# A change to a kernel

A Trainium2 kernel in raw Bass. Each change is traced through the code before it is run; then its result is given, and at the end why.

## The inputs

From the reference program:

~~~python
kernel_name = 'mk_pixart_seq_d4_seqx_r8_5ee1e1'
~~~

The reference program's inputs, by name, type and shape:

~~~text
x: float32 [16, 128, 128]
cond_1024: float32 [16, 128]
ctx_1024: float32 [16, 77, 128]
mask_BxS2_bf1: bool [16, 77]
mask_SxS_bk0: bool [128, 128]
L0_xcond_W_mod: float32 [128, 768]
L0_xcond_b_mod: float32 [768]
L0_xcond_W_qkv: float32 [128, 384]
L0_xcond_b_qkv: float32 [384]
L0_xcond_W_proj: float32 [128, 128]
L0_xcond_b_proj: float32 [128]
L0_xcond_W_qc: float32 [128, 128]
L0_xcond_b_qc: float32 [128]
L0_xcond_W_kvc: float32 [128, 256]
L0_xcond_b_kvc: float32 [256]
L0_xcond_W_cproj: float32 [128, 128]
L0_xcond_b_cproj: float32 [128]
L0_xcond_W_mlp1: float32 [128, 512]
L0_xcond_b_mlp1: float32 [512]
L0_xcond_W_mlp2: float32 [512, 128]
L0_xcond_b_mlp2: float32 [128]
L1_xcond_adaln_w: float32 [128, 768]
L1_xcond_adaln_b: float32 [768]
L1_xcond_qkv_w: float32 [128, 384]
L1_xcond_qkv_b: float32 [384]
L1_xcond_sa_proj_w: float32 [128, 128]
L1_xcond_sa_proj_b: float32 [128]
L1_xcond_q_w: float32 [128, 128]
L1_xcond_q_b: float32 [128]
L1_xcond_kv_w: float32 [128, 256]
L1_xcond_kv_b: float32 [256]
L1_xcond_ca_proj_w: float32 [128, 128]
L1_xcond_ca_proj_b: float32 [128]
L1_xcond_fc1_w: float32 [128, 512]
L1_xcond_fc1_b: float32 [512]
L1_xcond_fc2_w: float32 [512, 128]
L1_xcond_fc2_b: float32 [128]
L2_xcond_ln1_w: float32 [256, 128]
L2_xcond_ln1_b: float32 [256]
L2_xcond_ln2_w: float32 [256, 128]
L2_xcond_ln2_b: float32 [256]
L2_xcond_ln3_w: float32 [256, 128]
L2_xcond_ln3_b: float32 [256]
L2_xcond_qkv_w: float32 [384, 128]
L2_xcond_sa_out_w: float32 [128, 128]
L2_xcond_q_w: float32 [128, 128]
L2_xcond_k_w: float32 [128, 128]
L2_xcond_v_w: float32 [128, 128]
L2_xcond_ca_out_w: float32 [128, 128]
L2_xcond_ffn_w1: float32 [512, 128]
L2_xcond_ffn_b1: float32 [512]
L2_xcond_ffn_w2: float32 [128, 512]
L2_xcond_ffn_b2: float32 [128]
L3_xcond_adaLN_W: float32 [128, 1152]
L3_xcond_adaLN_b: float32 [1152]
L3_xcond_norm1_w: float32 [128]
L3_xcond_qkv_W: float32 [128, 384]
L3_xcond_attn_out_W: float32 [128, 128]
L3_xcond_normc_w: float32 [128]
L3_xcond_cq_W: float32 [128, 128]
L3_xcond_ck_W: float32 [128, 128]
L3_xcond_cv_W: float32 [128, 128]
L3_xcond_co_W: float32 [128, 128]
L3_xcond_norm2_w: float32 [128]
L3_xcond_mlp_W1: float32 [128, 512]
L3_xcond_mlp_b1: float32 [512]
L3_xcond_mlp_W2: float32 [512, 128]
L3_xcond_mlp_b2: float32 [128]
~~~

## The kernel

This version passes the check below. Parts that the changes do not touch are left out, as marked.

~~~python
from contextlib import ExitStack
import numpy as np
import concourse.bass as bass
from concourse import mybir
ALU = mybir.AluOpType
ACT = mybir.ActivationFunctionType
AX = mybir.AxisListType
F32 = mybir.dt.float32
BF16 = mybir.dt.bfloat16
U8 = mybir.dt.uint8
B, N, D = 16, 128, 128
H, HD = 16, 8
C = 77
FF = 512
NC = FF // D
GB = 2
GROUPS = B // GB
TOK = GB * N
HG = 4
NHG = H // HG
PARTS = 3
STACK = (3, 2, 1)
LOADS = 32 * len(STACK)
VT, VW = 6, 32
ONE_AT = 24
TILE_HEADS = [[0, 1, 2], [3, 4, 5], [6, 7, 8], [9, 10, 11], [12, 13], [14, 15]]
OUT_HEADS = [TILE_HEADS[t][k] for k in range(3) for t in range(4)] + [12, 14, 13, 15]
SCALE = float(HD) ** -0.5
BIG = 3.3895313892515355e38
SELF, CROSS, MLP = range(3)
def phase(kind, layer, **more):
    p = dict(kind=kind, layer=layer, mod=None, gate=None, bias=None, qk=None, rope=None, mask=False, eps=0,
             gelu=None)
    p.update(more)
    return p
PHASES = [
# ... lines 37 to 49 left out
NMOD, NGATE, NBIAS, NLAYER, NROPE = 10, 7, 8, 4, 3
NEXT = dict(unit=0, att=0, mlp=0, rope=0, gated=0, cross=0)
for p_ in PHASES:
    p_.update({k + "0": v for k, v in NEXT.items()})
    NEXT["unit"] += GROUPS
    NEXT["att"] += GROUPS * (p_["kind"] != MLP)
    NEXT["mlp"] += GROUPS * (p_["kind"] == MLP)
    NEXT["rope"] += GROUPS * (p_["rope"] is not None)
    NEXT["gated"] += GROUPS * (p_["gate"] is not None)
    NEXT["cross"] += GROUPS * (p_["kind"] == CROSS)
class Unit:
    def __init__(self, p, i, parity):
        self.p, self.i, self.par = p, i, parity
        self.kind, self.layer = p["kind"], p["layer"]
        self.T = N if self.kind == SELF else C
        self.attends = self.kind != MLP
    def n(self, sort="unit"):
        return self.p[sort + "0"] + self.i
    def seq(self, b=0):
        return GB * self.i + b
def static(n):
    if 0 <= n < GROUPS * len(PHASES):
        return Unit(PHASES[n // GROUPS], n % GROUPS, n % 2)
    return None
class Rows:
    def __init__(self, n, i, parity):
        self.number, self.i, self.par = n, i, parity
    def n(self):
        return self.number
    def seq(self, b=0):
        return GB * self.i + b
def alone(unit, n):
    last = n + 3 < GROUPS * len(PHASES)
    unit(*[static(m) for m in (n - 1, n, n + 1, n + 2)], Rows(n + 3, (n + 3) % GROUPS, (n + 3) % 2) if last else None)
def run(eng, unit):
    for k, p in enumerate(PHASES):
        first = GROUPS * k
        if p is PHASES[-1]:
            for n in range(first, first + GROUPS + 1):
                alone(unit, n)
            return
        alone(unit, first)
        alone(unit, first + 1)
        with eng.Fori(1, GROUPS // 2 - 1) as pair:
            for odd in range(2):
                third = pair * 2 + (odd + 3)
                unit(*[Unit(p, pair * 2 + (odd + m), (odd + m) % 2) for m in (-1, 0, 1, 2)],
                     Rows(third + first, third % GROUPS if odd else third, (odd + 3) % 2))
        alone(unit, first + GROUPS - 2)
        alone(unit, first + GROUPS - 1)
VC = VT * VW
WQ, WK, WV, WO, CQ, CK, CV, CO, W1, W2, WEND = np.cumsum([0, D, D, VC, D, D, D, VC, D, FF, FF]).tolist()
def build(nc, x, cond_t, ctx_tok, ctx_t, w, wrot, modw, modb, gatew, gateb, normw, colb, rowb, rowv, mlpb,
          smask, cmask, cmask_t, ident, identb, jmask4, sel, ropec, ropes, out):
    with ExitStack() as ctx:
        def sb(name, shape, dt=F32):
            return ctx.enter_context(nc.sbuf_tensor(name, shape, dt))
        X = sb("X", [N, B, D])
        W = sb("W", [D, NLAYER, WEND])
        WR = sb("WR", [D, NROPE, 2, D])
        SCL = sb("SCL", [D, NMOD, B])
        SHF = sb("SHF", [D, NMOD, B])
        CTXT = sb("CTXT", [D, B * C])
        CTXN = sb("CTXN", [D, B * C])
        COLB = sb("COLB", [D, 8])
        ROWB = sb("ROWB", [N, NBIAS, D])
        ROWV = sb("ROWV", [N, 8, VC])
        MLPB = sb("MLPB", [D, NLAYER, NC])
        ID = sb("ID", [N, N])
        IDB = sb("IDB", [N, N], BF16)
        J4 = sb("J4", [N, HG])
        SEL = sb("SEL", [N, GB * NHG, N], BF16)
        RC = sb("RC", [D, NROPE, 2 * TOK])
        RS = sb("RS", [D, NROPE, 2 * TOK])
        SM = sb("SM", [N, N], BF16)
        CM = sb("CM", [N, B, C], BF16)
        CMT = sb("CMT", [C, B])
        ONE = sb("ONE", [N, N], BF16)
        NHALF = sb("NHALF", [N, B])
        EPS = sb("EPS", [N, len(PHASES) * GROUPS * GB])
        LSC = sb("LSC", [D, len(PHASES), B])
        LSH = sb("LSH", [D, len(PHASES), B])
        XN = sb("XN", [N, GB, D])
        ST = sb("STAT", [N, GB, 6])
        HOLD = sb("HOLD", [N, 1])
        HELD = sb("HELD", [N, 1])
        MV = sb("MV", [N, GB, 2])
        VE = sb("VE", [N, GB])
        RSTD = sb("RSTD", [N, GB])
        XNT = sb("XNT", [D, 2, TOK])
        GATE = sb("GATE", [N, 2, GB, D])
        CG = sb("CG", [D, 2, GB * C])
        CMG = sb("CMG", [N, 2, GB, C], BF16)
        CMTG = sb("CMTG", [C, 2, GB])
        WORK = sb("WORK", [D, 4, 2 * TOK])
        QKT, T1, T2, R1 = [WORK[:, k, :] for k in range(4)]
        PT = sb("PT", [D, PARTS, 2 * TOK], BF16)
        QH = sb("QH", [N, 2, H, TOK], BF16)
        KH = sb("KH", [N, 2, H * TOK], BF16)
        VX = sb("VX", [N, 2, GB, VC])
        VXC = sb("VXC", [N, 2, GB, VC])
        MX = sb("MX", [N, GB * H])
        MHL = sb("MHL", [N, 2, N // 2], BF16)
        MBD = sb("MBD", [N, 2, HG, N], BF16)
        PR = sb("PR", [N, GB, H * N])
        HT = sb("HT", [D, 2, NC, TOK])
        OSA = sb("OSA", [N, GB, 3 * N])
        OSB = sb("OSB", [N // 2, GB, 2 * N])
        RDEN = sb("RDEN", [N, H])
        OQ = sb("OQ", [N, GB, D])
        OT = sb("OT", [D, GB, N])
        YT = sb("YT", [N, 2, GB, D])
        CRAW = PR[:, 0, :].rearrange("p (b d) -> p b d", b=B)
        GATEW = HT[:, :, :, :].rearrange("p u c t -> p (u c t)")[:, 0:NGATE * D]
        G = WORK[0:B, :, :].rearrange("p a t -> p (a t)")[:, 0:2 * NGATE * D].rearrange("p (a c) -> p a c", a=2)
        MODW = sb("MODW", [D, 2, NMOD * D])
        CST = sb("CST", [C, B, 6])
        CMV = sb("CMV", [C, B, 2])
        CVE = sb("CVE", [C, 2, B])
        CS = sb("CS", [D, 2, B])
        CT = sb("CT", [D, 3, B])
        MODB = sb("MODB", [D, 2 * NMOD])
        NORMW = sb("NORMW", [D, 3])
        MU8 = sb("MU8", [N, N + B], U8)
        CM8 = sb("CM8", [1, B * C], U8)
        gate_dram = nc.dram_tensor("gate_rows", (B, NGATE * D), F32, kind="Internal").ap()
        q_dram = nc.dram_tensor("q_parts", (2, PARTS, D, TOK), BF16, kind="Internal").ap()
        ks_dram = nc.dram_tensor("k_parts", (2, PARTS, D, TOK), BF16, kind="Internal").ap()
        kc_dram = nc.dram_tensor("k_context_parts", (2, PARTS, D, GB * C), BF16, kind="Internal").ap()
        SC = ctx.enter_context(nc.psum_tensor("SC", [N, 4, 512], F32))
        POA = ctx.enter_context(nc.psum_tensor("POA", [N, 512], F32))
        POB = ctx.enter_context(nc.psum_tensor("POB", [N, 512], F32))
        TP = ctx.enter_context(nc.psum_tensor("TP", [N, 2, 512], F32))
        TR, PY = TP[:, 0, :], TP[:, 1, :]
        PYOT = PY[:, 2 * D:3 * D]
        PYM = PY[:, 3 * D:3 * D + N // 2].bitcast(BF16)
# ... lines 186 to 191 left out
        names = ("cond_in mods_in gatew_in small_in modb_in rows_in ctx_in ctxt_in const_in wrot_in gate_out gate_in out_done "
# ... lines 193 to 195 left out
                 "qk_psum v_psum rope_parts rotated part1 rest1 part2 part3 parts_out qk_in v_ready "
                 "s_psum mx_ready neg_hi neg_ready m_psum mbd_ready st_psum p_ready o_psum oa_ready ob_ready "
                 "tr_psum rden_ready oq_ready ot_psum ot_ready y_psum yt_ready gated x_ready h_psum h_ready").split()
        S = {k: ctx.enter_context(nc.semaphore("s_" + k)) for k in names}
        x_in = [ctx.enter_context(nc.semaphore(f"s_x_in{i}")) for i in range(4)]
        w_in = [ctx.enter_context(nc.semaphore(f"s_w_in{i}")) for i in range(NLAYER)]
        block = ctx.enter_context(nc.Block())
        NCONST, NSMALL = 6, 5
        per_bank = 512 // C
        CBANKS = [(lo, min(lo + per_bank, B)) for lo in range(0, B, per_bank)]
        def wait(eng, name, value):
            if not isinstance(value, int) or value > 0:
                eng.wait_ge(S[name], value)
        def wl(layer, at, width=D):
            return W[:, layer, at:at + width]
        def weights(u):
            return (WQ, WK, WV, WO) if u.kind == SELF else (CQ, CK, CV, CO)
        def width(u):
            return TOK + GB * u.T
        def k_dram(u):
            return ks_dram if u.kind == SELF else kc_dram
        @block.sync
        def _(sp):
# ... lines 219 to 229 left out
            sp.wait_ge(S["kh_zero"], 1)
            def ahead(*values):
                return [v if isinstance(v, int) else sp.to_reg(v) for v in values]
            def stack(u):
                a = u.n("att")
                loaded, split, left, used = ahead(LOADS * a, a + 1, 32 * (a + 1), 4 * (a - 1))
                wait(sp, "qk_in", loaded)
                wait(sp, "part3", split)
# ... lines 238 to 250 left out
            def gates(u):
                if u.p["gate"] is not None:
                    used, last = ahead(u.n() - 1 + GROUPS, 16 * u.n("gated"))
                    wait(sp, "x_ready", used)
                    wait(sp, "gate_in", last)
                    at = u.p["gate"] * D
                    sp.dma_start(GATE[:, u.par, :, :],
                                 gate_dram[bass.ds(u.seq(), GB), at:at + D].partition_broadcast(N))\
                      .then_inc(S["gate_in"], 16)
            def unit(prev, u, nxt, nxt2, rows):
                if nxt2 and nxt2.attends:
                    stack(nxt2)
                if nxt:
                    gates(nxt)
                if prev and prev.p is PHASES[-1]:
                    wait(sp, "x_ready", *ahead(prev.n() + 1 + GROUPS))
                    sp.dma_start(out[bass.ds(prev.seq(), GB)].rearrange("b t d -> t b d"),
                                 X[:, bass.ds(prev.seq(), GB), :]).then_inc(S["out_done"], 16)
# ... lines 269 to 278 left out
        def _(act):
# ... lines 280 to 300 left out
            def normed(u):
                wait(act, "xnt_psum", u.n() + 1)
                for b in range(GB):
                    row = bass.ds(GB * u.n() + b, 1)
                    act.activation(XNT[:, u.par, b * N:b * N + N], TR[:, b * N:b * N + N], ACT.Identity,
                                   bias=shifts[:, row], scale=scales[:, row]).then_inc(S["xnt_ready"], 1)
            def first_part(u):
                a, end = u.n("att"), width(u)
                wait(act, "parts_out", 32 * a)
                if u.p["rope"] is not None:
                    wait(act, "rotated", u.n("rope") + 1)
                    act.activation(PT[:, 0, 0:end], QKT[:, 0:end], ACT.Copy).then_inc(S["part1"], 1)
# ... lines 313 to 321 left out
            def second_part(u):
                a, end = u.n("att"), width(u)
                wait(act, "rest1", a + 1)
                act.activation(PT[:, 1, 0:end], R1[:, 0:end], ACT.Copy).then_inc(S["part2"], 1)
            def transposed(u, b):
                wait(act, "ot_psum", 2 * u.n("att") + b + 1)
                act.activation(OT[:, b, :], PYOT, ACT.Copy).then_inc(S["ot_ready"], 1)
            def probabilities(u, k):
                b, pr = divmod(k, 2)
                more = {}
                if u.p["mask"] and u.kind == CROSS:
                    more = dict(bias=CMTG[:, u.par, b:b + 1])
                wait(act, "st_psum", 4 * u.n("att") + k + 1)
                act.activation(PR[0:u.T, b, pr * 1024:pr * 1024 + 1024], SC[0:u.T, 2:4, :],
                               ACT.Exp, **more).then_inc(S["p_ready"], 1)
            def outputs(u, b):
                wait(act, "o_psum", 2 * u.n("att") + b + 1)
                act.activation(OSA[:, b, :], POA[:, 0:3 * N], ACT.Copy).then_inc(S["oa_ready"], 1)
            def hidden(u):
                f = ACT.Gelu if u.p["gelu"] == "erf" else ACT.Gelu_apprx_tanh
                for c in range(NC):
                    wait(act, "h_psum", NC * u.n("mlp") + c + 1)
                    act.activation(HT[:, u.par, c, :], SC[:, c, 0:TOK], f,
                                   bias=MLPB[:, u.layer, c:c + 1]).then_inc(S["h_ready"], 1)
            def unit(prev, u, nxt, nxt2, rows):
                late = prev and prev.attends
                now = u and u.attends
                soon = nxt and nxt.attends
                lone = nxt and not soon and now
                ahead = nxt2 and nxt2.attends
                if now:
                    if u.p["mask"] and u.kind == CROSS:
                        wait(act, "cm_ready", 2 * (u.i + 1))
                    probabilities(u, 0)
                if ahead:
                    first_part(nxt2)
                turned = ahead and nxt2.p["rope"] is not None
                if late and not turned:
                    transposed(prev, 0)
                if now:
                    probabilities(u, 1)
                if ahead:
                    second_part(nxt2)
                if late and turned:
                    transposed(prev, 0)
                if now:
                    probabilities(u, 2)
                if late:
                    transposed(prev, 1)
                if now:
                    outputs(u, 0)
                    probabilities(u, 3)
                if rows and not lone:
                    if nxt and not soon:
                        hidden(nxt)
                    normed(rows)
                if now:
                    outputs(u, 1)
                if lone or not rows:
                    if nxt and not soon:
                        hidden(nxt)
                    if rows:
# ... lines 384 to 390 left out
            for k, (lo, hi) in enumerate(CBANKS):
                act.wait_ge(S["ct_psum"], k + 1)
                act.activation(CTXN[:, C * lo:C * hi], SC[:, k, 0:C * (hi - lo)], ACT.Copy).then_inc(S["ct_ready"], 1)
            alone(unit, -1)
            run(act, unit)
        @block.gpsimd
        def _(pool):
            def hold():
                return pool.tensor_tensor(HELD[:, :], NHALF[:, 0:1], NHALF[:, 0:1], ALU.mult)
# ... lines 400 to 419 left out
            def moments(u):
                n = u.n()
                wait(pool, "ln_moments", n + 1)
                pool.tensor_tensor(VE[:, :], MV[:, :, 1], EPS[:, bass.ds(n * GB, GB)], ALU.add).then_inc(S["var_eps"], 1)
                wait(pool, "var_eps", n + 1)
                pool.tensor_tensor(RSTD[:, :], VE[:, :], NHALF[:, 0:GB], ALU.pow).then_inc(S["rstd_ready"], 1)
            def context(u):
                wait(pool, "v_psum", u.n("att"))
                hold()
                src = CTXN if u.layer == 0 else CTXT
                pool.tensor_copy(CG[:, u.par, :], src[:, bass.ds(C * u.seq(), GB * C)]).then_inc(S["cg_ready"], 1)
            def third_part(u):
                a, end = u.n("att"), width(u)
                wait(pool, "part2", a + 1)
                pool.tensor_tensor(PT[:, 2, 0:end], R1[:, 0:end], PT[:, 1, 0:end], ALU.subtract)\
                    .then_inc(S["part3"], 1)
            def masks(u):
                wait(pool, "p_ready", 4 * (u.n("att") - 1))
                hold()
                pool.tensor_copy(CMG[:, u.par, :, :], CM[:, bass.ds(u.seq(), GB), :]).then_inc(S["cm_ready"], 1)
                pool.tensor_copy(CMTG[:, u.par, :], CMT[:, bass.ds(u.seq(), GB)]).then_inc(S["cm_ready"], 1)
            def add(u):
                mine = bass.ds(u.seq(), GB)
                wait(pool, "yt_ready", u.n() + 1)
                if u.p["gate"] is not None:
                    wait(pool, "gate_in", 16 * (u.n("gated") + 1))
                    pool.tensor_tensor(YT[:, u.par, :, :], YT[:, u.par, :, :], GATE[:, u.par, :, :], ALU.mult)\
                        .then_inc(S["gated"], 1)
                    wait(pool, "gated", u.n("gated") + 1)
                pool.tensor_tensor(X[:, mine, :], X[:, mine, :], YT[:, u.par, :, :], ALU.add).then_inc(S["x_ready"], 1)
            def unit(prev, u, nxt, nxt2, rows):
                if nxt and nxt.kind == CROSS and nxt.p["mask"]:
                    masks(nxt)
                if rows:
                    moments(rows)
                if nxt2 and nxt2.attends:
                    third_part(nxt2)
                if nxt2 and nxt2.kind == CROSS:
                    context(nxt2)
                if prev:
                    add(prev)
# ... lines 461 to 481 left out
        def _(dve):
# ... lines 483 to 513 left out
            for n, p in enumerate(PHASES):
                if p["mod"] is not None:
                    if n and PHASES[n - 1]["mod"] is not None:
                        runs[-1][2] += 1
                    else:
# ... lines 519 to 522 left out
            def stats(u):
                n = u.n()
                wait(dve, "x_ready", n + 1)
                for b in range(GB):
                    ins = dve.bn_stats(ST[:, b, :], X[:, bass.ds(u.seq(b), 1), :])
                ins.then_inc(S["ln_stats"], 1)
                wait(dve, "ln_stats", n + 1)
                dve.tensor_copy(HOLD[:, :], ST[:, 0, 0:1])
                for b in range(GB):
                    ins = dve.bn_aggr(MV[:, b, :], ST[:, b, :])
                ins.then_inc(S["ln_moments"], 1)
            def normalise(u):
                n = u.n()
                wait(dve, "rstd_ready", n + 1)
                wait(dve, "xnt_psum", n)
                for b in range(GB):
                    ins = dve.tensor_scalar(XN[:, b, :], X[:, bass.ds(u.seq(b), 1), :], MV[:, b, 0:1],
                                            RSTD[:, b:b + 1], ALU.subtract, ALU.mult)
                ins.then_inc(S["xn_ready"], 1)
            def residual(u):
                n = u.n()
                wait(dve, "y_psum", n + 1)
                wait(dve, "x_ready", n - 1 + GROUPS)
                y = PY[:, 0:GB * D].rearrange("p (b d) -> p b d", b=GB)
                if u.p["bias"] is None:
                    dve.tensor_copy(YT[:, u.par, :, :], y).then_inc(S["yt_ready"], 1)
                else:
                    row = ROWB[:, u.p["bias"]:u.p["bias"] + 1, :].to_broadcast([N, GB, D])
                    dve.tensor_tensor(YT[:, u.par, :, :], y, row, ALU.add).then_inc(S["yt_ready"], 1)
            def v_tiles(u):
                a = u.n("att")
                wait(dve, "v_psum", a + 1)
                dst = VX if u.kind == SELF else VXC
                k = u.p["att0"] // GROUPS
                dve.tensor_tensor(dst[0:u.T, u.par, :, :], POA[0:u.T, 0:GB * VC].rearrange("p (b c) -> p b c", b=GB),
                                  ROWV[0:u.T, k:k + 1, :].to_broadcast([u.T, GB, VC]), ALU.add)\
                   .then_inc(S["v_ready"], 1)
            def rotate(u):
                a, end, r = u.n("att"), width(u), u.p["rope"]
                wait(dve, "qk_psum", a + 1)
                dve.tensor_tensor(T1[:, 0:end], POB[:, 0:end], RC[:, r, 0:end], ALU.mult)\
                   .then_inc(S["rope_parts"], 1)
                dve.tensor_tensor(T2[:, 0:end], TR[:, 0:end], RS[:, r, 0:end], ALU.mult)\
                   .then_inc(S["rope_parts"], 1)
                wait(dve, "rope_parts", 2 * (u.n("rope") + 1))
                dve.tensor_tensor(QKT[:, 0:end], T1[:, 0:end], T2[:, 0:end], ALU.add).then_inc(S["rotated"], 1)
            def rest(u):
                a, end = u.n("att"), width(u)
                wait(dve, "part1", a + 1)
                wait(dve, "part3", a)
                if u.p["qk"] is None:
                    src = POB if u.p["rope"] is None else QKT
                    dve.tensor_tensor(R1[:, 0:end], src[:, 0:end], PT[:, 0, 0:end], ALU.subtract)\
                       .then_inc(S["rest1"], 1)
                    return
                for k, (lo, hi) in enumerate(((0, TOK), (TOK, end))):
                    c = u.p["qk"] + k
                    last = dve.scalar_tensor_tensor(out=R1[:, lo:hi], in0=POB[:, lo:hi], scalar=COLB[:, c:c + 1],
                                                    in1=PT[:, 0, lo:hi], op0=ALU.add, op1=ALU.subtract)
                last.then_inc(S["rest1"], 1)
            def maxima(u, k):
                wait(dve, "s_psum", 4 * u.n("att") + k + 1)
                bank = SC[:, 0:2, 0:HG * u.T].rearrange("p g (h k) -> p g h k", h=HG)
                dve.tensor_reduce(MX[:, 8 * k:8 * k + 8].rearrange("p (g h) -> p g h", g=2), bank, AX.X, ALU.max)\
                   .then_inc(S["mx_ready"], 1)
            def divide(u, b):
                k = 2 * u.n("att") + b
                wait(dve, "tr_psum", k + 1)
                dve.reciprocal(RDEN[:, :], sums).then_inc(S["rden_ready"], 1)
                wait(dve, "rden_ready", k + 1)
                dve.tensor_tensor(OQ[:, b, 0:96].rearrange("p (i t d) -> p i t d", i=3, t=4), own_a,
                                  RDEN[:, 0:12].rearrange("p (i t) -> p i t", i=3).unsqueeze(3)
                                  .to_broadcast([N, 3, 4, HD]), ALU.mult)
                dve.tensor_tensor(OQ[:, b, 96:128].rearrange("p (i t d) -> p i t d", i=2, t=2), own_b,
                                  RDEN[:, 12:16].rearrange("p (i t) -> p i t", i=2).unsqueeze(3)
                                  .to_broadcast([N, 2, 2, HD]), ALU.mult).then_inc(S["oq_ready"], 1)
            def outputs(u, b):
                wait(dve, "o_psum", 2 * u.n("att") + b + 1)
                dve.tensor_copy(OSB[:, b, :], POB[0:N // 2, 0:2 * N]).then_inc(S["ob_ready"], 1)
            def negated(u):
                a = u.n("att")
                wait(dve, "mx_ready", 4 * (a + 1))
                dve.tensor_scalar(MHL[:, 0, 0:GB * H], MX[:, :], -1.0, None, ALU.mult).then_inc(S["neg_hi"], 1)
                wait(dve, "neg_hi", a + 1)
                dve.scalar_tensor_tensor(out=MHL[:, 1, 0:GB * H], in0=MX[:, :], scalar=-1.0, in1=MHL[:, 0, 0:GB * H],
                                         op0=ALU.mult, op1=ALU.subtract).then_inc(S["neg_ready"], 1)
            def spread(u):
                a = u.n("att")
                wait(dve, "m_psum", a + 1)
                dve.tensor_tensor(MBD[:, u.par, :, :], PYM.unsqueeze(1).to_broadcast([N, HG, N]),
                                  J4[:, :].unsqueeze(2).to_broadcast([N, HG, N]), ALU.mult).then_inc(S["mbd_ready"], 1)
            def unit(prev, u, nxt, nxt2, rows):
                late = prev and prev.attends
                now = u and u.attends
                soon = nxt and nxt.attends
                ahead = nxt2 and nxt2.attends
                if rows:
                    stats(rows)
                if soon:
                    v_tiles(nxt)
                turned = ahead and nxt2.p["rope"] is not None
                if turned:
                    rotate(nxt2)
                if late and not turned:
                    divide(prev, 0)
                if soon:
                    maxima(nxt, 0)
                if ahead:
                    rest(nxt2)
                if late:
                    divide(prev, 0 if turned else 1)
                if rows:
                    normalise(rows)
                if soon:
                    maxima(nxt, 1)
                if late and turned:
                    divide(prev, 1)
                if now:
                    outputs(u, 0)
                if soon:
                    maxima(nxt, 2)
                if prev:
                    residual(prev)
                if soon:
                    maxima(nxt, 3)
                    negated(nxt)
                if now:
                    outputs(u, 1)
                if soon:
                    spread(nxt)
            alone(unit, -3)
            dve.wait_ge(S["gatew_in"], 32)
            for k, (lo, hi) in enumerate(((0, 4 * D), (4 * D, NGATE * D))):
                dve.wait_ge(S["g_psum"], k + 1)
                dve.tensor_tensor(G[:, 1, lo:hi], (POA, POB)[k][0:B, 0:hi - lo], G[:, 0, lo:hi], ALU.add)\
                   .then_inc(S["g_ready"], 1)
            dve.wait_ge(S["small_in"], 16 * NSMALL)
            dve.wait_ge(S["const_set"], 5)
            for dst, src in ((SM[:, :], MU8[:, 0:N]), (CMT[:, :], MU8[0:C, N:N + B]),
                             (CM[0:1, :, :], CM8[:, :].rearrange("p (b c) -> p b c", b=B))):
                dve.tensor_scalar(dst, src, -1.0, BIG, ALU.add, ALU.mult).then_inc(S["mask_ready"], 1)
            for k in (0, 2, 4, 6):
                dve.tensor_scalar(COLB[:, k:k + 1], COLB[:, k:k + 1], SCALE, None, ALU.mult).then_inc(S["mask_ready"], 1)
            dve.wait_ge(S["const_in"], 16 * NCONST)
            dve.wait_ge(S["rows_in"], 32)
            dve.wait_ge(S["const_set"], 9)
            dve.wait_ge(S["gate_out"], 16)
            alone(unit, -2)
            dve.wait_ge(S["cmoments"], 1)
            dve.wait_ge(S["crstd"], 1)
            for b in range(B):
                last = dve.tensor_scalar(CRAW[0:C, b, :], CRAW[0:C, b, :], CMV[:, b, 0:1], CVE[:, 1, b:b + 1],
                                         ALU.subtract, ALU.mult)
            last.then_inc(S["cn_ready"], 1)
            alone(unit, -1)
            run(dve, unit)
        @block.tensor
        def _(pe):
            def mm(o, l, r, start=True, stop=True, **more):
                return pe.matmul(o, l, r, start=start, stop=stop, **more)
            pe.wait_ge(S["cond_ready"], 1)
            for part in range(2):
                pe.wait_ge(S["mods_in"], 32)
                if part:
                    pe.wait_ge(S["mod_step"], 1)
                for k in range(NMOD):
                    at = part * 256 + k * B
                    last = mm(PY[:, at:at + B], MODW[:, part, k * D:k * D + D], CS[:, 0 if k < 4 else 1, :])
                last.then_inc(S["mod_psum"], 1)
            pe.wait_ge(S["gatew_in"], 32)
            mm(POA[0:B, 0:4 * D], CS[:, 0, :], GATEW[:, 0:4 * D]).then_inc(S["g_psum"], 1)
            mm(POB[0:B, 0:3 * D], CS[:, 1, :], GATEW[:, 4 * D:7 * D]).then_inc(S["g_psum"], 1)
            pe.wait_ge(S["const_in"], 16 * NCONST)
            def normed(u):
                wait(pe, "xnt_ready", GB * u.n())
                wait(pe, "xn_ready", u.n() + 1)
                for b in range(GB):
                    last = pe.transpose(TR[:, b * N:b * N + N], XN[:, b, :], ID[:, :])
                last.then_inc(S["xnt_psum"], 1)
            def source(u):
                return XNT[:, u.par, :] if u.kind == SELF else CG[:, u.par, :]
            def project_v(u):
                wait(pe, "oa_ready", 2 * (u.n("att") - 1))
                if u.kind == CROSS:
                    wait(pe, "cg_ready", u.n("cross") + 1)
                for b in range(GB):
                    last = mm(POA[0:u.T, b * VC:b * VC + VC], source(u)[:, b * u.T:b * u.T + u.T],
                              wl(u.layer, weights(u)[2], VC))
                last.then_inc(S["v_psum"], 1)
            def project_qk(u):
                wq, wk = [wl(u.layer, k) for k in weights(u)[:2]]
                x, end = XNT[:, u.par, :], width(u)
                src = x
                if u.kind == CROSS:
                    src = (CTXN if u.layer == 0 else CTXT)[:, bass.ds(C * u.seq(), GB * C)]
                wait(pe, "xnt_ready", GB * (u.n() + 1))
                wait(pe, "ob_ready", 2 * (u.n("att") - 2))
                if isinstance(u.i, int) and u.i == 0:
                    layer = u.layer
                    pe.wait_ge(w_in[layer], 16)
                    pe.wait_ge(S["wq_scaled"], 2 * layer + 2 if layer < 2 else 2 * NLAYER + NROPE)
                    if u.kind == CROSS:
                        pe.wait_ge(S["ctxt_in"], 16)
                last = mm(POB[:, 0:TOK], wq, x)
                last = mm(POB[:, TOK:end], wk, src)
                if u.p["rope"] is not None:
                    mm(TR[:, 0:TOK], WR[:, u.p["rope"], 0, :], x)
                    last = mm(TR[:, TOK:end], WR[:, u.p["rope"], 1, :], src)
                last.then_inc(S["qk_psum"], 1)
            def keys(u, h, b):
                k = KH[:, u.par, 0:H * GB * u.T].rearrange("p (h t) -> p h t", h=H)
                return k[:, h, b * u.T:b * u.T + u.T]
            def scores(u, k):
                b, a = k // 2, u.n("att")
                if k == 0:
                    wait(pe, "qk_in", LOADS * (a + 1))
                    if u.p["mask"] and u.kind == CROSS:
                        wait(pe, "cm_ready", 2 * (u.i + 1))
                wait(pe, "mx_ready", 4 * a + k)
                masked = u.p["mask"]
                for bank in range(2):
                    g = 2 * (k % 2) + bank
                    whole = SC[:, bank, 0:HG * u.T].rearrange("p (h k) -> p h k", h=HG)
                    if masked and u.kind == SELF:
                        mm(whole, IDB[:, :], SM[:, :].unsqueeze(1).to_broadcast([N, HG, N]), stop=False,
                           skip_group_check=True)
                    elif masked:
                        mm(whole, ONE[:, :], CMG[:, u.par, b:b + 1, :].to_broadcast([N, HG, C]), stop=False,
                           skip_group_check=True)
                    for j in range(HG):
                        last = mm(whole[:, j, :], QH[:, u.par, HG * g + j, b * N:b * N + N], keys(u, HG * g + j, b),
                                  start=not masked, skip_group_check=masked)
                last.then_inc(S["s_psum"], 1)
            def shifted(u, k):
                b, pr = divmod(k, 2)
                a = u.n("att")
                wait(pe, "p_ready", 4 * a + k)
                masked = u.p["mask"] and u.kind == SELF
                for bank in range(2):
                    g = 2 * pr + bank
                    dst = SC[0:u.T, 2 + bank, :].rearrange("p (h q) -> p h q", h=HG)
                    if masked:
                        mm(dst, SM[:, :], IDB[:, :].unsqueeze(1).to_broadcast([N, HG, N]), stop=False,
                           skip_group_check=True)
                    else:
                        mm(dst, SEL[:, NHG * b + g, 0:u.T], MBD[:, u.par, :, :], stop=False, skip_group_check=True)
                    for j in range(HG):
                        last = mm(dst[:, j, :], keys(u, HG * g + j, b), QH[:, u.par, HG * g + j, b * N:b * N + N],
                                  start=False, stop=not masked, skip_group_check=True)
                    if masked:
                        last = mm(dst, SEL[:, NHG * b + g, 0:u.T], MBD[:, u.par, :, :], start=False, skip_group_check=True)
                last.then_inc(S["st_psum"], 1)
            def values(u, b):
                wait(pe, "p_ready", 4 * u.n("att") + 2 * b + 2)
                v = (VX if u.kind == SELF else VXC)[:, u.par, b, :]
                for t, heads in enumerate(TILE_HEADS):
                    bank, row = (POA, t) if t < 4 else (POB, t - 4)
                    n = len(heads) * N
                    last = mm(bank[VW * row:VW * row + VW, 0:n], v[:, VW * t:VW * t + VW],
                              PR[:, b, heads[0] * N:heads[0] * N + n])
                last.then_inc(S["o_psum"], 1)
            def to_rows(u, b):
                k = 2 * u.n("att") + b
                wait(pe, "oa_ready", k + 1)
                wait(pe, "ob_ready", k + 1)
                for i in range(3):
                    pe.transpose(TR[:, i * N:i * N + N], OSA[:, b, i * N:i * N + N], ID[:, :])
                for i in range(2):
                    at = 3 * N + i * N // 2
                    last = pe.transpose(TR[:, at:at + N // 2], OSB[:, b, i * N:i * N + N], ID[0:N // 2, 0:N // 2])
                last.then_inc(S["tr_psum"], 1)
            def to_features(u, b):
                wait(pe, "oq_ready", 2 * u.n("att") + b + 1)
                pe.transpose(PYOT, OQ[:, b, :], ID[:, :]).then_inc(S["ot_psum"], 1)
            def project_out(u, b):
                wait(pe, "ot_ready", 2 * u.n("att") + b + 1)
                last = mm(PY[:, b * D:b * D + D], OT[:, b, :], wl(u.layer, weights(u)[3]))
                if b == GB - 1:
                    last.then_inc(S["y_psum"], 1)
            def hidden(u, chunks):
                for c in chunks:
                    wait(pe, "h_ready", NC * (u.n("mlp") - 1) + c + 1)
                    mm(SC[:, c, 0:TOK], wl(u.layer, W1 + c * D), XNT[:, u.par, :]).then_inc(S["h_psum"], 1)
            def mlp_out(u):
                wait(pe, "h_ready", NC * (u.n("mlp") + 1))
                wait(pe, "yt_ready", u.n())
                for b in range(GB):
                    for c in range(NC):
                        last = mm(PY[:, b * D:b * D + D], HT[:, u.par, c, b * N:b * N + N], wl(u.layer, W2 + c * D),
                                  start=c == 0, stop=c == NC - 1)
                last.then_inc(S["y_psum"], 1)
            def unit(prev, u, nxt, nxt2, rows):
                late = prev and prev.attends
                now = u and u.attends
                soon = nxt and nxt.attends
                ahead = nxt2 and nxt2.attends
                turned = ahead and nxt2.p["rope"] is not None
                if ahead:
                    project_qk(nxt2)
                if now:
                    wait(pe, "mbd_ready", u.n("att") + 1)
                    shifted(u, 0)
                if nxt and not soon and not now:
                    wait(pe, "xnt_ready", GB * (nxt.n() + 1))
                    hidden(nxt, range(NC))
                if late:
                    if nxt2:
                        wait(pe, "xnt_ready", GB * (nxt2.n() + 1))
                    if not turned:
                        to_rows(prev, 0)
                if soon:
                    if u and not now:
                        wait(pe, "h_ready", NC * (u.n("mlp") + 1))
                    scores(nxt, 0)
                if late and not turned:
                    wait(pe, "yt_ready", prev.n())
                    to_features(prev, 0)
                if now:
                    shifted(u, 1)
                if late and turned:
                    wait(pe, "rope_parts", 2 * (nxt2.n("rope") + 1))
                    to_rows(prev, 0)
                if late and not turned:
                    project_out(prev, 0)
                    to_rows(prev, 1)
                if soon:
                    scores(nxt, 1)
                if late and turned:
                    wait(pe, "yt_ready", prev.n())
                    to_features(prev, 0)
                if now:
                    shifted(u, 2)
                if late and turned:
                    project_out(prev, 0)
                    to_rows(prev, 1)
                if now:
                    if soon:
                        wait(pe, "v_ready", nxt.n("att") + 1)
                    if ahead:
                        wait(pe, "rest1", nxt2.n("att") + 1)
                    values(u, 0)
                if late:
                    to_features(prev, 1)
                if soon:
                    scores(nxt, 2)
                if now:
                    shifted(u, 3)
                if late:
                    project_out(prev, 1)
                if u and not now:
                    mlp_out(u)
                lone = nxt and not soon and now
                if rows and not lone:
                    if ahead and not late:
                        wait(pe, "rest1", nxt2.n("att") + 1)
                    normed(rows)
                if soon:
                    scores(nxt, 3)
                if now:
                    wait(pe, "oa_ready", 2 * u.n("att") + 1)
                    wait(pe, "ob_ready", 2 * u.n("att") + 1)
                    values(u, 1)
                if soon:
                    wait(pe, "neg_ready", nxt.n("att") + 1)
                    pe.transpose(PYM, MHL[:, :, :].rearrange("p a c -> p (a c)"), IDB[:, :]).then_inc(S["m_psum"], 1)
                if ahead:
                    project_v(nxt2)
                if lone:
                    wait(pe, "xnt_ready", GB * (nxt.n() + 1))
                    hidden(nxt, range(NC))
                    if rows:
                        normed(rows)
            alone(unit, -3)
            pe.wait_ge(S["mod_step"], 3)
            pe.wait_ge(S["g_ready"], 2)
            pe.wait_ge(S["const_set"], 9)
            alone(unit, -2)
            pe.wait_ge(S["cn_ready"], 1)
            for k, (lo, hi) in enumerate(CBANKS):
                for b in range(lo, hi):
                    last = pe.transpose(SC[:, k, C * (b - lo):C * (b - lo + 1)], CRAW[0:C, b, :], ID[0:C, 0:C])
                last.then_inc(S["ct_psum"], 1)
            pe.wait_ge(S["ct_ready"], len(CBANKS))
            alone(unit, -1)
            run(pe, unit)
def kernel(**inputs):
    import ml_dtypes
    import concourse.bacc as bacc
    from concourse.bass_utils import run_bass_kernel_spmd
    t = {k: np.asarray(v) for k, v in inputs.items()}
    L = [{k[9:]: v for k, v in t.items() if k.startswith(f"L{n}_xcond_")} for n in range(4)]
    a, b, c, d = L
    def cut(m, n):
        return m[..., n * D:(n + 1) * D]
    by_width = np.arange(D).reshape(H, HD).T.reshape(-1)
    swap = np.arange(D).reshape(H, 2, HD // 2)[:, ::-1].reshape(-1)[by_width]
    outs = np.concatenate([np.arange(h * HD, h * HD + HD) for h in OUT_HEADS])
    def tiles(m, one=0.0):
        r = np.zeros(m.shape[:-1] + (VT, VW), m.dtype)
        for k, heads in enumerate(TILE_HEADS):
            r[..., k, 0:HD * len(heads)] = m[..., heads[0] * HD:(heads[-1] + 1) * HD]
        r[..., ONE_AT] = one
        return r.reshape(m.shape[:-1] + (VC,))
    def blocks(wt):
        return np.concatenate([wt[k * D:k * D + D] for k in range(NC)], axis=1)
    def layer(q, k, v, o, cq, ck, cv, co, w1, w2):
        return np.concatenate([q[:, by_width], k[:, by_width], tiles(v), o[outs], cq[:, by_width], ck[:, by_width],
                               tiles(cv), co[outs], w1, blocks(w2)], axis=1)
    qkv2 = c["qkv_w"].T
    w = np.stack([
        layer(*[cut(a["W_qkv"], n) for n in range(3)], a["W_proj"], a["W_qc"], cut(a["W_kvc"], 0), cut(a["W_kvc"], 1),
              a["W_cproj"], a["W_mlp1"], a["W_mlp2"]),
        layer(*[cut(b["qkv_w"], n) for n in range(3)], b["sa_proj_w"], b["q_w"], cut(b["kv_w"], 0), cut(b["kv_w"], 1),
              b["ca_proj_w"], b["fc1_w"], b["fc2_w"]),
        layer(*[cut(qkv2, n) for n in range(3)], c["sa_out_w"].T, c["q_w"].T, c["k_w"].T, c["v_w"].T,
              c["ca_out_w"].T, c["ffn_w1"].T, c["ffn_w2"].T),
        layer(*[cut(d["qkv_W"], n) for n in range(3)], d["attn_out_W"], d["cq_W"], d["ck_W"], d["cv_W"],
# ... lines 940 to 961 left out
    rowv = np.stack([tiles(m, 1.0) for m in (cut(a["b_qkv"], 2), cut(a["b_kvc"], 1), cut(b["qkv_b"], 2),
                                             cut(b["kv_b"], 1))] + [tiles(np.zeros(D, np.float32), 1.0)] * 4)
    mlpb = np.stack([x.reshape(NC, D).T for x in (a["b_mlp1"], b["fc1_b"], c["ffn_b1"], d["mlp_b1"])], axis=1)
    row = np.arange(N)
    jmask4 = (row[:, None] % HG == np.arange(HG)).astype(np.float32)
    sel = np.repeat((row[:, None] % (N // 2) // HG == np.arange(GB * NHG))[:, :, None], N, axis=2)\
        .astype(ml_dtypes.bfloat16)
    half = HD // 2
# ... lines 970 to 973 left out
    pos[0] = np.tile(tok, 2 * GB)
    pos[1, :TOK] = np.tile(tok, GB)
    pos[1, TOK:TOK + GB * C] = np.tile(np.arange(C), GB)
    pos[2] = np.tile(tok % (N // 2), 2 * GB)
# ... lines 978 to 990 left out
    args = {k[3:]: nc.dram_tensor(k, v.shape, mybir.dt.from_np(v.dtype), kind="ExternalInput").ap()
            for k, v in arrays.items()}
    out = nc.dram_tensor("out", (B, N, D), F32, kind="ExternalOutput").ap()
# ... lines 994 to 997 left out
~~~

## The check

Each version is built for the chip and then run in the instruction-level simulator with its race detector on. The run must end, and the outputs must be finite and agree with the reference within bounds. A version can fail by a data race, a semaphore race, a deadlock, NaN or inf, wrong values, a read of memory that it has not written, or a refusal by the build. The simulator fills memory that was never written with NaN and refuses most reads of bytes that still belong to an earlier tile.

## Change 1, to the kernel above

~~~diff
--- before.py
+++ after.py
@@ -580,9 +580,10 @@
                     last = dve.scalar_tensor_tensor(out=R1[:, lo:hi], in0=POB[:, lo:hi], scalar=COLB[:, c:c + 1],
                                                     in1=PT[:, 0, lo:hi], op0=ALU.add, op1=ALU.subtract)
                 last.then_inc(S["rest1"], 1)
-            def maxima(u, k):
+            def maxima(u, k, wide):
                 wait(dve, "s_psum", 4 * u.n("att") + k + 1)
-                bank = SC[:, 0:2, 0:HG * u.T].rearrange("p g (h k) -> p g h k", h=HG)
+                first = 2 * (wide and k % 2)
+                bank = SC[:, first:first + 2, 0:HG * u.T].rearrange("p g (h k) -> p g h k", h=HG)
                 dve.tensor_reduce(MX[:, 8 * k:8 * k + 8].rearrange("p (g h) -> p g h", g=2), bank, AX.X, ALU.max)\
                    .then_inc(S["mx_ready"], 1)
             def divide(u, b):
@@ -625,26 +626,28 @@
                     rotate(nxt2)
                 if late and not turned:
                     divide(prev, 0)
-                if soon:
-                    maxima(nxt, 0)
-                if ahead:
+                if ahead and not now:
+                    rest(nxt2)
+                if soon:
+                    maxima(nxt, 0, not now)
+                if ahead and now:
                     rest(nxt2)
                 if late:
                     divide(prev, 0 if turned else 1)
                 if rows:
                     normalise(rows)
                 if soon:
-                    maxima(nxt, 1)
+                    maxima(nxt, 1, not now)
                 if late and turned:
                     divide(prev, 1)
                 if now:
                     outputs(u, 0)
                 if soon:
-                    maxima(nxt, 2)
+                    maxima(nxt, 2, not now)
                 if prev:
                     residual(prev)
                 if soon:
-                    maxima(nxt, 3)
+                    maxima(nxt, 3, not now)
                     negated(nxt)
                 if now:
                     outputs(u, 1)
@@ -732,17 +735,17 @@
             def keys(u, h, b):
                 k = KH[:, u.par, 0:H * GB * u.T].rearrange("p (h t) -> p h t", h=H)
                 return k[:, h, b * u.T:b * u.T + u.T]
-            def scores(u, k):
+            def scores(u, k, wide):
                 b, a = k // 2, u.n("att")
                 if k == 0:
                     wait(pe, "qk_in", LOADS * (a + 1))
                     if u.p["mask"] and u.kind == CROSS:
                         wait(pe, "cm_ready", 2 * (u.i + 1))
-                wait(pe, "mx_ready", 4 * a + k)
+                wait(pe, "mx_ready", 4 * a + k - (wide and k > 0))
                 masked = u.p["mask"]
                 for bank in range(2):
                     g = 2 * (k % 2) + bank
-                    whole = SC[:, bank, 0:HG * u.T].rearrange("p (h k) -> p h k", h=HG)
+                    whole = SC[:, 2 * (wide and k % 2) + bank, 0:HG * u.T].rearrange("p (h k) -> p h k", h=HG)
                     if masked and u.kind == SELF:
                         mm(whole, IDB[:, :], SM[:, :].unsqueeze(1).to_broadcast([N, HG, N]), stop=False,
                            skip_group_check=True)
@@ -830,10 +833,10 @@
                         wait(pe, "xnt_ready", GB * (nxt2.n() + 1))
                     if not turned:
                         to_rows(prev, 0)
-                if soon:
-                    if u and not now:
-                        wait(pe, "h_ready", NC * (u.n("mlp") + 1))
-                    scores(nxt, 0)
+                if u and not now and soon:
+                    mlp_out(u)
+                if soon:
+                    scores(nxt, 0, not now)
                 if late and not turned:
                     wait(pe, "yt_ready", prev.n())
                     to_features(prev, 0)
@@ -846,7 +849,7 @@
                     project_out(prev, 0)
                     to_rows(prev, 1)
                 if soon:
-                    scores(nxt, 1)
+                    scores(nxt, 1, not now)
                 if late and turned:
                     wait(pe, "yt_ready", prev.n())
                     to_features(prev, 0)
@@ -864,12 +867,12 @@
                 if late:
                     to_features(prev, 1)
                 if soon:
-                    scores(nxt, 2)
+                    scores(nxt, 2, not now)
                 if now:
                     shifted(u, 3)
                 if late:
                     project_out(prev, 1)
-                if u and not now:
+                if u and not now and not soon:
                     mlp_out(u)
                 lone = nxt and not soon and now
                 if rows and not lone:
@@ -877,7 +880,7 @@
                         wait(pe, "rest1", nxt2.n("att") + 1)
                     normed(rows)
                 if soon:
-                    scores(nxt, 3)
+                    scores(nxt, 3, not now)
                 if now:
                     wait(pe, "oa_ready", 2 * u.n("att") + 1)
                     wait(pe, "ob_ready", 2 * u.n("att") + 1)
~~~

### Trace

1. The diff, hunk by hunk.
 - `maxima(u, k, wide)`: the read of `SC` moves from banks 0-1 to banks 2-3 when `wide` and k is odd. It still writes `MX` and increments `mx_ready`.
 - DVE `unit`: when `ahead and not now`, `rest(nxt2)` moves before `maxima(nxt, 0)`. All four `maxima` calls take `not now`.
 - `scores(u, k, wide)`: the wait becomes `4 * a + k - (wide and k > 0)`, and odd k writes banks 2-3 when wide.
 - PE `unit`, early: the `h_ready` wait before `scores(nxt, 0)` goes, and `mlp_out(u)` takes its place when `u and not now and soon`. It touches `PY`, `HT`, `h_ready`, `yt_ready` and `y_psum`.
 - PE `unit`, later: the old `mlp_out(u)` stays only for `not soon`. The `scores` calls pass `not now`.

2. Arithmetic of `wide`. `not now` is a bool. For False, `2 * (wide and k % 2)` is 0 and the subtrahend is False, so addresses and wait values are the old ones. For True, k = 0, 1, 2, 3 gives first banks 0, 2, 0, 2 and waits 4a, 4a, 4a+1, 4a+2. `first:first + 2` ends at 4 at most, inside `[N, 4, 512]`. Writer and reader use the same bank, since both get `not now` in the same unit call.

3. Does a wide `scores` overwrite a bank whose maxima is unread? k = 2 rewrites banks 0-1 after `mx_ready` 4a+1, which is `maxima(.,0)`. k = 3 rewrites banks 2-3 after 4a+2, which is `maxima(.,1)`. DVE increments in order k, so the counts name the right reads. These accesses are ordered.

4. Next call, with that unit as `u`: `shifted(u, 0)` writes banks 2-3. PE first does `wait(pe, "mbd_ready", u.n("att") + 1)`. `spread` follows `negated`, which waits `mx_ready` 4(a+1), so `maxima(.,3)` has finished with banks 2-3. The following `scores(nxt, 0)` waits 4a' with a' = a+1. Both pairs of banks are covered.

5. First wide call, `alone(unit, -1)`: `u` and `prev` are None, and `nxt` is unit 0. `CBANKS` is (0,6), (6,12), (12,16), so the context transposes used banks 0 to 2. PE does `pe.wait_ge(S["ct_ready"], len(CBANKS))` before this call, so ACT has read them. `mlp_out` is skipped because `u` is None.

6. Does the earlier `rest(nxt2)` close a cycle in that call? It waits `part1` a+1 and `part3` a. `part1` comes from ACT's `first_part(nxt2)`, partly left out. With `now` false ACT issues it with no `probabilities` before it. Its rope wait, `rotated`, comes from `rotate(nxt2)`, still above `rest` on DVE. `qk_psum` comes from `project_qk(nxt2)`, first in PE's unit. `part3` a belongs to the previous attention unit, issued by Pool in an earlier call. Nothing printed there needs `scores(nxt, 0)`.

7. The new place of `mlp_out`. Its text is:
 `wait(pe, "h_ready", NC * (u.n("mlp") + 1))`
 `wait(pe, "yt_ready", u.n())`.
 The first wait also replaces the removed guard: ACT's Gelu reads of `SC` banks 0-3 are complete before `scores(nxt, ...)` overwrites them. That half is sound, and the `h_ready` supply comes from `hidden(nxt)` issued by ACT in the preceding call.

8. Who supplies `yt_ready` up to `u.n()`? Only `residual` increments it, once per unit. In DVE's `unit`, it appears as `if prev: residual(prev)`. In the call with `u` number n, it serves unit n-1. Entering that call, units 0 to n-2 have been served, so the count is n-1, and `mlp_out(u)` needs n. The missing increment is `residual(prev)` of this same call.

9. Where is `residual(prev)` on DVE's queue? The order is `stats(rows)`, `v_tiles(nxt)`, possibly `rotate`, `rest(nxt2)`, `maxima(nxt, 0)`, `normalise(rows)`, `maxima(nxt, 1)`, `maxima(nxt, 2)`, then `residual(prev)`. `maxima(nxt, 0)` does `wait(dve, "s_psum", 4 * u.n("att") + k + 1)`. With a the attention number of `nxt`, this is 4a+1. Earlier attention units supplied exactly 4a, so it needs `scores(nxt, 0)` of this call.

10. Where is `scores(nxt, 0)` on PE's queue? It stands directly after `mlp_out(u)`. A waiting instruction on PE stalls those issued behind it: the Trainium skill's TensorE page states that MATMULs start and complete in program order, with only LDWEIGHTS pulled ahead. The VectorE queue is strict FIFO by the same page. So PE waits on `yt_ready` n from `residual(prev)`; DVE waits on `s_psum` 4a+1 from `scores(nxt, 0)`, behind PE's wait. That is a cycle.

11. Does the triggering call occur? It needs `u` MLP, `nxt` attending and `prev` present. `PHASES` is partly left out. GROUPS = 16/2 = 8, so at the end of any MLP phase followed by an attention phase, `alone(unit, first + GROUPS - 1)` has `u` as MLP unit i = 7, `prev` as MLP unit i = 6 and `nxt` as unit 0 of the next phase. The removed `if u and not now: wait(pe, "h_ready", ...)` inside `if soon` served precisely this seam, and four layers each carry W1/W2 and attention weights. If the first MLP phase is third, n = 23: `mlp_out` wants `yt_ready` 23 while DVE has given 22.

12. Could the old order have had the same cycle? There `mlp_out(u)` came after `scores(nxt, 2)`. DVE could finish `maxima(nxt, 0..2)` and run `residual(prev)`, whose `y_psum` n came from the previous call's `mlp_out(prev)`. Its `x_ready` wait is n-2+GROUPS for prev number n-1, fed by earlier adds. So the old order advanced, and moving `mlp_out` ahead of `scores(nxt, 0)` is what ties the knot.

13. Other waits in the seam call: `to_features` uses `yt_ready` `prev.n()`, which is n-1 and already met, but `late` is false here anyway. `mlp_out(u)` with `not soon` keeps its former position, so units inside the MLP phase are unaffected.

14. Weighing. The bank alternation, its counts and the moved `rest` hold on the printed lines. The cycle between PE's `yt_ready` wait and DVE's `s_psum` wait does not depend on timing, since both queues are in order and each needed increment lies behind the other's wait. The forecast is a deadlock at the first MLP-to-attention seam, before any output is complete.

Verdict before the run: it deadlocks (chance of passing: 3 in 100).

### Result

The version deadlocked.

~~~text
DeadlockException: Deadlock detected!
simulate(): machine quiescent with 42 timeline(s) still parked — deadlock:
  core 0 I-11269: parked on SemWait { wait: SyncWait { sync_type: semaphore, id: 171, ant_name: Some("s_yt_ready"), wait_mode: sem_ge_imm, wait_value: Some(23), wait_reg: None }, receive_overhead_ns: 29 }
  core 0 I-1903: parked on SemWait { wait: SyncWait { sync_type: semaphore, id: 139, ant_name: Some("s_xnt_psum"), wait_mode: sem_ge_imm, wait_value: Some(27), wait_reg: None }, receive_overhead_ns: 8 }
[cut]
~~~

## Trying a fix

Steps 8 to 11 found this fault: `s_yt_ready` at 23 is `mlp_out(u)` with u.n() = 23, and `s_xnt_psum` at 27 is ACT's `normed(rows)` for unit 26. The message is cut after these. At that seam `residual(prev)` must precede `maxima(nxt, 0)`; this keeps the early `mlp_out`.

~~~diff
--- before.py
+++ after.py
@@ -627,4 +627,7 @@
                 if late and not turned:
                     divide(prev, 0)
+                seam = prev and soon and not now
+                if seam:
+                    residual(prev)
                 if ahead and not now:
                     rest(nxt2)
@@ -645,5 +648,5 @@
                 if soon:
                     maxima(nxt, 2, not now)
-                if prev:
+                if prev and not seam:
                     residual(prev)
                 if soon:
~~~

Unit 22's `residual` needs `y_psum` 23, from `mlp_out(prev)` in the preceding call, and `x_ready` 29, from adds already queued. It then supplies `yt_ready` 23 before DVE waits for scores, so PE proceeds. Each unit still gets one increment, and `PY` is read before its rewrite. The remaining risk is a second fault hidden behind the deadlock, likely in the wide banks or in left-out ACT waits; the printed counts show none. Chance of passing: 88 in 100.

The patched version passed the check.

The pass confirms that the parked wait is gone; the patched version was not run on a chip. The patch cures the fault and keeps `mlp_out(u)` early and the bank alternation. At the seam `rest(nxt2)` and the first three `maxima` now queue behind `residual(prev)`, as the fourth did before; no run tested whether its place ahead of `rest` matters. "`s_yt_ready` at 23 is `mlp_out(u)`" says too much: Pool's `add` of unit 22 waits for that count too.

## Why change 1 failed

On in-order queues, a wait may stand ahead of an increment only if the wait's own supply does not need that increment. The original kernel was protected by issuing `mlp_out` after `scores(nxt, 2)`: DVE could pass its first three `maxima` and run `residual(prev)`. A chip should hang too (not run): the waits can never be met, a cause of hangs the Trainium skill lists under debugging hangs.

The trace in hindsight. The forecast was right, with the real cause. Steps 8 to 10 decided it and hold. Step 11 rested on the left-out `PHASES` for its example n = 23; the parked value agrees with it. Step 6 leaned on the partly left-out `first_part`. The patched version keeps the bank alternation and the `rest` ahead of `maxima(nxt, 0)`, and its pass under this check agrees with steps 2 to 6.

To carry over. When a block is moved earlier on one engine's in-order queue, take each wait inside it, find where the other engine issues the matching increment, and check that nothing ahead of that increment waits, directly or through another engine, on work now behind the moved block.
